# A change to a kernel

A Trainium2 kernel in raw Bass for eight cores. Each change is traced through the code before it is run; then its result is given, and at the end why.

## The inputs

From the reference program:

~~~python
kernel_name = 'mk_vit_tower_d2_tok_img1024_r4_b74220'
~~~

The reference program's inputs, by name, type and shape, before any split over the cores:

~~~text
x: float32 [16, 3, 96, 96]
L0_tok_W1: float32 [768, 256]
L0_tok_b1: float32 [256]
L0_tok_W2: float32 [256, 256]
L0_tok_b2: float32 [256]
L0_attn_qkv_w: float32 [256, 768]
L0_attn_qkv_b: float32 [768]
L0_attn_out_w: float32 [256, 256]
L0_attn_out_b: float32 [256]
L0_attn_w1: float32 [256, 1024]
L0_attn_b1: float32 [1024]
L0_attn_w2: float32 [1024, 256]
L0_attn_b2: float32 [256]
L0_attn_g1: float32 [256]
L0_attn_be1: float32 [256]
L0_attn_g2: float32 [256]
L0_attn_be2: float32 [256]
L0_ffn_shared_up: float32 [2, 128, 256]
L0_ffn_shared_down: float32 [2, 256, 128]
L0_ffn_routed_up: float32 [16, 128, 256]
L0_ffn_routed_down: float32 [16, 256, 128]
L0_ffn_router_w: float32 [16, 256]
L1_attn_Wq: float32 [256, 256]
L1_attn_bq: float32 [256]
L1_attn_Wk: float32 [256, 256]
L1_attn_bk: float32 [256]
L1_attn_Wv: float32 [256, 256]
L1_attn_bv: float32 [256]
L1_attn_Wo: float32 [256, 256]
L1_attn_bo: float32 [256]
L1_ffn_in_proj_w: float32 [4, 768, 256]
L1_ffn_in_proj_b: float32 [4, 768]
L1_ffn_out_proj_w: float32 [4, 256, 256]
L1_ffn_out_proj_b: float32 [4, 256]
L1_ffn_ln1_w: float32 [4, 256]
L1_ffn_ln1_b: float32 [4, 256]
L1_ffn_lin1_w: float32 [4, 1024, 256]
L1_ffn_lin1_b: float32 [4, 1024]
L1_ffn_lin2_w: float32 [4, 256, 1024]
L1_ffn_lin2_b: float32 [4, 256]
L1_ffn_ln2_w: float32 [4, 256]
L1_ffn_ln2_b: float32 [4, 256]
L1_ffn_gate_w: float32 [4, 256]
L1_ffn_gate_b: float32 [4]
~~~

## The kernel

This version passes the check below. Parts that the changes do not touch are left out, as marked.

~~~python
from contextlib import ExitStack
import numpy as np
import concourse.bass as bass
from concourse import mybir
F32 = mybir.dt.float32
ALU = mybir.AluOpType
ACT = mybir.ActivationFunctionType
AX = mybir.AxisListType
P = 128
CORES = 8
IMAGES = 16
IMG = IMAGES // CORES
TOK = 36
T = IMG * TOK
D = 256
C = D // P
HEADS = 16
HD = D // HEADS
PATCH = 768
KP = PATCH // P
FF = 1024
FB = FF // P
W1_PARTS = 3
KW = KP // W1_PARTS
BANK = 512
SHARED, ROUTED, TOPK = 2, 16, 4
MOE = SHARED + ROUTED
EXPERTS, TOP2 = 4, 2
LN_EPS = 1e-5
ATTN_EPS = 1e-6
ROW = 64
PADDED = TOK + ROW
HC = P // HD
HB = HC // 2
# ... lines 35 to 38 left out
UP_GROUPS = [(e, min(PER_BANK, MOE - e)) for e in range(0, MOE, PER_BANK)]
# ... lines 40 to 74 left out
    last = f"e{EXPERTS - 1}_qkv"
# ... lines 76 to 86 left out
GROUP = 4
SPAN = 5
HALVES = 2
# ... lines 90 to 92 left out
K_BLOCK = K_IDENT + P
K_HALF = K_BLOCK + P + HC
K_STACK = K_HALF + HB
K_IMAGE = K_STACK + D
K_FIRST = K_IMAGE + IMG
K_ROLE = K_FIRST + ROUTED
K_GROUP = K_ROLE + HEADS // 4
K_SHAPE = K_GROUP + GROUP
# ... lines 101 to 114 left out
def mix_places():
    first = np.zeros((P, 2, HALVES, IMG, 2, SPAN), np.float32)
# ... lines 117 to 125 left out
def build_tower(nc, patches, weights, biases, rows, residuals, router, gate, be2, constants, out):
# ... lines 127 to 129 left out
    with ExitStack() as ctx:
        def sb(name, shape):
            return ctx.enter_context(nc.sbuf_tensor(name, shape, F32))
        def sem(name):
            return ctx.enter_context(nc.semaphore(name))
        a_bank = [ctx.enter_context(nc.psum_tensor(f"a_bank{i}", [P, BANK], F32)) for i in range(3)]
        s_bank = ctx.enter_context(nc.psum_tensor("s_bank", [P, 2, BANK], F32))
        a_bank += [s_bank[:, 0], s_bank[:, 1]]
        f_bank = [ctx.enter_context(nc.psum_tensor(f"f_bank{i}", [P, BANK], F32)) for i in range(3)]
        w = sb("w", [P, held])
        kc = sb("kc", [P, K_SHAPE])
        bias = sb("bias", [P, nbias])
# ... lines 142 to 146 left out
        be2_rows = sb("be2_rows", [EXPERTS, D])
# ... lines 148 to 152 left out
        mv = sb("mv", [T, 2, 2])
        var_eps = sb("var_eps", [T, 2])
# ... lines 155 to 161 stand in the diff
        scratch = sb("scratch", [P, HEADS ** 3])
        taken = [0]
        def part(partitions, *shape):
            at = taken[0]
            taken[0] = at + int(np.prod(shape))
            assert taken[0] <= HEADS ** 3
            names = "abcd"[:len(shape)]
            return scratch[0:partitions, at:taken[0]].rearrange(
                f"p ({' '.join(names)}) -> p {' '.join(names)}", **dict(zip(names[1:], shape[1:])))
# ... lines 171 to 179 left out
        pick = sb("pick", [T, 4, ROUTED])
        top = sb("top", [T, 8])
        lim = sb("lim", [T, 1])
# ... lines 183 to 188 left out
        heads_o = part(P, QUERIES, HD)
        omask = part(P, HALF, GROUP, HD)
        omask_rest = part(P, GROUP, HD)
        share = part(P, HALF, GROUP)
        pe_prod = heads_prod[:, 0:SUMMED].rearrange("p a b d -> p (a b d)").rearrange("p (s a b) -> p s a b", a=SUMMED, b=HEADS)
        x_first = part(P, C, P)
# ... lines 195 to 201 stand in the diff
        xe = sb("xe", [T, D])
        xm = sb("xm", [P, C, IMG])
        xm_t = sb("xm_t", [P, C, IMG, TOK])
        lg = sb("lg", [T, 8])
        gw = sb("gw", [T, EXPERTS])
        gw_t = sb("gw_t", [EXPERTS, T])
# ... lines 208 to 217 left out
        def late_part(*shape, partitions=T):
            nonlocal late
            at, late = late, late + int(np.prod(shape))
            assert late <= late_end
            names = "abc"[:len(shape)]
            return w[0:partitions, at:late].rearrange(
                f"p ({' '.join(names)}) -> p {' '.join(names)}", **dict(zip(names[1:], shape[1:])))
# ... lines 225 to 238 stand in the diff
        x1 = sb("x1", [P, C, T])
        acc = sb("acc", [T, D])
        w_dma = {name: sem(f"{name}_dma") for name in source}
        patch_dma, ident_dma, shape_dma, bias_dma, row_dma, gates_dma = (
            sem(n) for n in ("patch_dma", "ident_dma", "shape_dma", "bias_dma", "row_dma", "gates_dma"))
        zeros_set, row_zero = sem("zeros_set"), sem("row_zero")
        first_row_zero, first_row_set = sem("first_row_zero"), sem("first_row_set")
        norm_centred, norm_ready, norm_ready_act = sem("norm_centred"), sem("norm_ready"), sem("norm_ready_act")
        norm_t_full, norm_t_ready = sem("norm_t_full"), sem("norm_t_ready")
        sum_full = sem("sum_full")
        up_full, hid_ready = sem("up_full"), sem("hid_ready")
        var_ready, rstd_ready = sem("var_ready"), sem("rstd_ready")
        residual_ready = sem("residual_ready")
        half_set, dve_step = sem("half_set"), sem("dve_step")
# ... lines 253 to 263 left out
        rest_out, dve_products, pe_sums = sem("rest_out"), sem("dve_products"), sem("pe_sums")
        q_copied, first_copied, pool_products = sem("q_copied"), sem("first_copied"), sem("pool_products")
        rest_ready, heads_full, heads_in, heads_exp, heads_out = (
            sem(n) for n in ("rest_ready", "heads_full", "heads_in", "heads_exp", "heads_out"))
        mix_full, mix_ready = sem("mix_full"), sem("mix_ready")
        stacked, pads_zero, x_ob_ready = sem("stacked"), sem("pads_zero"), sem("x_ob_ready")
        attn_taken, residual_dma, bias1_ready, x1_gained = (
            sem(n) for n in ("attn_taken", "residual_dma", "bias1_ready", "x1_gained"))
        means_ready, logits_full, gate_in, gate_exp, gate_ready = (
# ... lines 273 to 289 stand in the diff
        def weight(name, k, n, cols):
            at = place[name].start + k * n
            return w[:, at + cols.start:at + cols.stop]
        def bc(name, c):
            at = bcol[name][0] + c
# ... lines 295 to 306 stand in the diff
                return [a_bank[0], a_bank[4], a_bank[1], a_bank[3]][r // 2 % 4][0:T, D * (r % 2):D * (r % 2 + 1)]
            return [a_bank[3], f_bank[0]][r - (ROUTED - 2)][0:T, 0:D]
        rows_of = [slice(ROW * i, ROW * i + TOK) for i in range(IMG)]
        toks_of = [slice(TOK * i, TOK * (i + 1)) for i in range(IMG)]
        tokens = slice(0, T)
        class Tally:
            def __init__(self, eng):
                self.eng, self.n = eng, {}
            def more(self, s, by=1):
                self.n[s.name] = self.n.get(s.name, 0) + by
                self.eng.wait_ge(s, self.n[s.name])
        score_sums = a_bank[3][:, 0:SUMMED * HEADS].rearrange("p (a h) -> p a h", h=HEADS)
        value_sums = a_bank[1][:, 0:SUMMED * HD].rearrange("p (a d) -> p a d", d=HD)
        mixed = a_bank[0][:, 0:IMG * 2 * TOK]
# ... lines 321 to 326 stand in the diff
                sp.dma_start(w[:, place[name]], weights[:, source[name]]).then_inc(w_dma[name], 16)
            names = iter(source)
            for k in range(W1_PARTS):
                load(next(names))
            sp.dma_start(kc[:, K_IDENT:K_BLOCK], constants[:, K_IDENT:K_BLOCK]).then_inc(ident_dma, 16)
            for _ in range(2):
                load(next(names))
            sp.dma_start(kc[:, K_BLOCK:], constants[:, K_BLOCK:]).then_inc(shape_dma, 16)
# ... lines 335 to 353 left out
        def _(pool):
            t = Tally(pool)
            def root(n=0):
                t.more(var_ready)
                nc.gpsimd.tensor_tensor(rstd[:, n:n + 1], var_eps[:, n:n + 1], minus_half[:], ALU.pow
                                        ).then_inc(rstd_ready, 1)
# ... lines 360 to 379 left out
            nc.gpsimd.tensor_tensor(heads_prod[:, on_pool], q_sb[:, on_pool].unsqueeze(2).to_broadcast(cube),
                                    k_sb.unsqueeze(1).to_broadcast(cube), ALU.mult).then_inc(pool_products, 1)
            pool.wait_ge(first_copied, 2)
            pool.wait_ge(heads_exp, 1)
            nc.gpsimd.tensor_tensor(heads_prod[:, on_pool], hs[:, on_pool].unsqueeze(2).to_broadcast(cube),
                                    v_sb.unsqueeze(1).to_broadcast(cube), ALU.mult).then_inc(pool_products, 1)
            pool.wait_ge(residual_dma, 16)
            nc.gpsimd.tensor_tensor(bias1, bias1, bias2, ALU.add).then_inc(bias1_ready, 1)
            root()
            pool.wait_ge(norm_ready, 5)
# ... lines 390 to 408 stand in the diff
            def wait_weight(name):
                pe.wait_ge(w_dma[name], 16)
            def project(o, lhs, name, n, cols, kn=C, start=True, stop=True):
                for k in range(kn):
                    last = nc.tensor.matmul(o, lhs[:, k], weight(name, k, n, cols),
                                            start=start and k == 0, stop=stop and k == kn - 1)
                return last
            def transpose_tokens(o, src, n=C):
                for c in range(n):
                    last = nc.tensor.transpose(o[:, T * c:T * (c + 1)], src[:, P * c:P * (c + 1)], ident(tokens, T))
                return last
# ... lines 420 to 529 left out
            def moe_up(e):
                g, j = divmod(e, PER_BANK)
                _, n = UP_GROUPS[g]
# ... lines 533 to 541 left out
            def moe_down(e):
# ... lines 543 to 552 left out
                product = nc.tensor.matmul(total if r < 0 else routed_place(r), act_t[:, e],
# ... lines 554 to 621 left out
            def mix(n):
                first = TOK * n // (2 * GROUP)
# ... lines 624 to 643 left out
            project(total, xt, "l1_out", D, slice(0, D), start=False).then_inc(sum_full, 1)
# ... lines 645 to 653 stand in the diff
                    last = nc.tensor.matmul(a_bank[2][0:STACK * TOK, D * i:D * (i + 1)],
                                            xt3[:, IMG * k + i].rearrange("p s t -> p (s t)"),
                                            weight("e0_qkv", k, 3 * D, slice(2 * D, 3 * D)),
                                            start=k == 0, stop=k == C - 1)
# ... lines 658 to 674 stand in the diff
                    for i in range(IMG):
# ... lines 676 to 687 stand in the diff
                                               ident(slice(0, PADDED), PADDED))
                    if g in (3, len(STACKS) - 1):
# ... lines 690 to 696 stand in the diff
                        pe.wait_ge(p_t_ready, 2 * e + g // 4 + 1)
                    f = slice(HD * STACK_AT[g], HD * (STACK_AT[g] + n))
                    for i in range(IMG):
                        last = nc.tensor.matmul(a_bank[2][rows_of[i], f], pt[0:n * TOK, g, rows_of[i]],
                                                v_stack[0:n * TOK, i, f], start=True, stop=True)
                last.then_inc(o_full, 1)
# ... lines 703 to 826 stand in the diff
            a = nc.scalar
            act_e.dma_start(xp[:], patches).then_inc(patch_dma, 16)
            nc.scalar.preload_act_table_set("silu_and_others")
            act_e.dma_start(bias[:], biases).then_inc(bias_dma, 16)
            act_e.wait_ge(row_zero, 1)
            act_e.dma_start(row[0:1], rows.unsqueeze(0)).then_inc(row_dma, 16)
            def features(o, c):
                return o[:, T * c:T * (c + 1)]
# ... lines 835 to 888 left out
            act_e.wait_ge(heads_full, 1)
            a.activation(k_sb.rearrange("p a d -> p (a d)"), f_bank[1][:, 0:D], ACT.Copy).then_inc(first_copied, 1)
            act_e.wait_ge(heads_full, 4)
            a.activation(v_sb, f_bank[2][:, 0:D].rearrange("p (a d) -> p d a", d=HD), ACT.Copy).then_inc(first_copied, 1)
            for n, own in enumerate((not_on_pe, on_pe)):
                act_e.wait_ge(heads_in, n + 1)
                a.activation(hs[:, own], hs[:, own], ACT.Exp, scale=HD ** -0.5).then_inc(heads_exp, 1)
            act_e.wait_ge(mix_full, 1)
# ... lines 897 to 908 stand in the diff
            def probs_t(e):
                act_e.wait_ge(p_t_full, 2 * e + 1)
                a.activation(pt[:, 0:4].rearrange("p g q -> p (g q)"), a_bank[0][0:STACK * TOK, 0:4 * PADDED], ACT.Copy
                             ).then_inc(p_t_ready, 1)
                act_e.wait_ge(p_t_full, 2 * e + 2)
                m = STACKS[-1] * TOK
                a.activation(pt[0:m, 4:].rearrange("p g q -> p (g q)"), a_bank[1][0:m, 0:2 * PADDED], ACT.Copy
                             ).then_inc(p_t_ready, 1)
# ... lines 917 to 987 stand in the diff
            v = nc.vector
            done = [0]
            def step(ins):
                done[0] += 1
                ins.then_inc(dve_step, 1)
                dve.wait_ge(dve_step, done[0])
            def variance(src, n=0):
                step(v.bn_stats(stats[:], src))
                step(v.bn_aggr(mv[:, n], stats[:]))
                v.tensor_scalar(var_eps[:, n:n + 1], mv[:, n, 1:2], LN_EPS, None, ALU.add).then_inc(var_ready, 1)
            def normalised(src, dst):
                t.more(rstd_ready)
                return v.tensor_scalar(dst, src, mv[:, 0, 0:1], rstd[:, 0:1], ALU.subtract, ALU.mult)
# ... lines 1001 to 1012 left out
            def select(values, least, first, count, ne, work):
                above, equal, nth = work[:, 0, 0:ne], work[:, 1, 0:ne], work[:, 2, 0:ne]
                step(v.tensor_scalar(above, values, least, None, ALU.is_gt))
                step(v.tensor_scalar(equal, values, least, None, ALU.is_equal))
                step(v.tensor_reduce(lim[:], above, AX.X, ALU.add))
                step(v.tensor_tensor_scan(nth, first, equal, 0.0, ALU.mult, ALU.add))
                step(v.tensor_scalar(nth, nth, lim[:, 0:1], None, ALU.add))
                step(v.scalar_tensor_tensor(nth, nth, float(count), equal, ALU.is_le, ALU.mult))
                step(v.tensor_tensor(above, above, nth, ALU.add))
                return above
# ... lines 1023 to 1077 left out
            keep = select(probs[:], top[:, TOPK - 1:TOPK], kc[tokens, K_FIRST:K_FIRST + ROUTED], TOPK, ROUTED, pick)
# ... lines 1079 to 1165 left out
            def values(e):
                m = STACK * TOK
                if e == 0:
                    dve.wait_ge(ev_full, 1)
# ... lines 1170 to 1173 left out
                    copies = v_copies
                v.tensor_tensor(v_stack[:], copies,
# ... lines 1176 to 1186 stand in the diff
                s4 = s_bank[0:PADDED, :, 0:C * HB * TOK].rearrange("p b (n k) -> p b n k", k=TOK)
                m3 = mx[:].rearrange("p (b n) -> p b n", b=2)
                step(v.tensor_reduce(m3, s4, AX.X, ALU.max))
                v.tensor_tensor(ex[:].rearrange("p (b n) k -> p b n k", b=2), s4,
                                m3.unsqueeze(3).to_broadcast([PADDED, 2, C * HB, TOK]), ALU.subtract
                                ).then_inc(scores_in, 1)
            def sums(e):
                dve.wait_ge(exp_ready, e + 1)
                step(v.tensor_reduce(mx[:], ex[:], AX.X, ALU.add))
                step(v.reciprocal(mx[:], mx[:]))
            def normalise_out(e):
                dve.wait_ge(o_full, e + 1)
                for r in rows_of:
# ... lines 1200 to 1239 stand in the diff
                else:
                    dve.wait_ge(acc_ready, e)
# ... lines 1242 to 1279 stand in the diff
def head_columns(order):
    return np.concatenate([np.arange(HD * n, HD * (n + 1)) for n in order])
def kernel(**inputs):
# ... lines 1283 to 1310 left out
    source, _, _, _ = weight_pieces()
    bcol, _ = bias_columns()
# ... lines 1313 to 1336 left out
~~~

## The check

Each version is built for the chip and then run in the instruction-level simulator with its race detector on. The run must end, and the outputs must be finite and agree with the reference within bounds. A version can fail by a data race, a semaphore race, a deadlock, NaN or inf, wrong values, a read of memory that it has not written, or a refusal by the build. The simulator fills memory that was never written with NaN and refuses most reads of bytes that still belong to an earlier tile. The race detector takes semaphore waits and drains, with what follows from them, as order. Queue order serves between TensorE's matmuls and transposes, except in the row-tile case below; on another engine it does not order a compute instruction's write after an earlier compute instruction's read, whatever the distance. It also counts as data races, when nothing orders them, two engines on one PSUM bank and 32-partition quadrant, reads included; two matmuls from different row tiles of one tiling mode into one bank and quadrant; and two Pool instructions in which different Q7 cores both read or both write the same 16 partitions, the cores being counted from each operand's start partition. A wait on an engine's compute instruction covers its earlier compute instructions. Most reads of SBUF or PSUM bytes last written under another tensor's name are refused, padding included.

## Change 1, to the kernel above

~~~diff
--- before.py
+++ after.py
@@ -155,7 +155,6 @@
         minus_half = sb("minus_half", [T, 1])
         rstd = sb("rstd", [T, 2])
         xt = sb("xt", [P, C, T])
-        ut = sb("ut", [T, FF])
         hid = sb("hid", [P, FB, T])
         qk = sb("qk", [T, 2 * D])
         den = sb("den", [PADDED, HEADS])
@@ -195,7 +194,7 @@
         x_rest = part(P, C, P)
         taken[0] = 0
         xt3 = part(P, C * IMG, STACK, TOK)
-        kx = part(P, C, HB, T)
+        kx = [part(P, C, HB, T) for _ in range(EXPERTS - 1)]
         v_stack = part(STACK * TOK, IMG, D)
         ex = part(PADDED, HEADS, TOK)
         pt = part(STACK * TOK, len(STACKS), PADDED)
@@ -225,14 +224,16 @@
         res_rows = early_part(5, EXPERTS, D)
         out_b, gain1, bias1, bias2, gain2 = (res_rows[:, i] for i in range(5))
         x_ob = early_part(EXPERTS, D)
-        x1_b = late_part(D)
+        x1_b = [late_part(D) for _ in range(2)]
+        kx.append(late_part(C, HB, T, partitions=P))
+        kt = late_part(EXPERTS, C, T, partitions=P)
         attn_sum = late_part(D)
         ffn_sum = late_part(D)
         v_tok = late_part(D)
         v_copies = late_part(IMG, D, partitions=STACK * TOK)
         k_sb = late_part(HEADS, HD, partitions=P)
         v_sb = late_part(HD, HEADS, partitions=P)
-        qt = sb("qt", [P, C, PADDED])
+        qt = sb("qt", [P, EXPERTS, C, PADDED])
         mx = sb("mx", [PADDED, HEADS])
         on = sb("on", [PADDED, D])
         ot = sb("ot", [P, C, T])
@@ -273,17 +274,15 @@
             sem(n) for n in ("means_ready", "logits_full", "gate_in", "gate_exp", "gate_ready"))
         gate_t_full, gate_t_ready, base_full, base_ready = (
             sem(n) for n in ("gate_t_full", "gate_t_ready", "base_full", "base_ready"))
-        first_k_full, first_k_copied = sem("first_k_full"), sem("first_k_copied")
-        eqk_full, eqk_copied, ev_full, ev_ready = (sem(n) for n in ("eqk_full", "eqk_copied", "ev_full", "ev_ready"))
+        ek_full, eq_full, ev_full, ev_ready = (sem(n) for n in ("ek_full", "eq_full", "ev_full", "ev_ready"))
         ev_copied, ev_dma = sem("ev_copied"), sem("ev_dma")
-        eqk_t_full, q_ready, k_ready = sem("eqk_t_full"), sem("q_ready"), sem("k_ready")
+        k_copied, q_ready, k_ready = sem("k_copied"), sem("q_ready"), sem("k_ready")
         scores_full, scores_in, exp_ready, p_t_full, p_t_ready = (
             sem(n) for n in ("scores_full", "scores_in", "exp_ready", "p_t_full", "p_t_ready"))
         o_full, o_ready, o_t_full, o_t_ready = (sem(n) for n in ("o_full", "o_ready", "o_t_full", "o_t_ready"))
         attn_full, z1_ready, z1_t_full, x1_ready, x1_b_ready = (
             sem(n) for n in ("attn_full", "z1_ready", "z1_t_full", "x1_ready", "x1_b_ready"))
-        eup_full, eup_copied, eup_t_full, relu_act, relu_dve = (
-            sem(n) for n in ("eup_full", "eup_copied", "eup_t_full", "relu_act", "relu_dve"))
+        eup_full, relu_ready = sem("eup_full"), sem("relu_ready")
         gain2_gated, ffn_full, ffn_taken, ffn_centred, acc_ready, out_dma = (
             sem(n) for n in ("gain2_gated", "ffn_full", "ffn_taken", "ffn_centred", "acc_ready", "out_dma"))
         block = ctx.enter_context(nc.Block())
@@ -295,12 +294,14 @@
             return bias[:, at:at + 1]
         def ident(r, n):
             return kc[r.start:r.stop, K_IDENT + r.start:K_IDENT + r.start + n]
-        def qk_banks(e):
-            return (f_bank[1], f_bank[0], f_bank[2]) if e == 1 else (a_bank[0], a_bank[1], a_bank[3])
-        def up_banks(e):
-            if e + 1 < EXPERTS:
-                return f_bank[0:2], (f_bank[2], f_bank[0])
-            return (a_bank[0], a_bank[2]), (f_bank[2], a_bank[1])
+        def k_place(e):
+            return [a_bank[3], f_bank[1], f_bank[2], a_bank[4]][e][:, 0:C * T]
+        def q_place(e):
+            return a_bank[1][:, 0:C * T] if e == 0 else [f_bank[1], f_bank[2], a_bank[4]][e - 1][:, C * T:2 * C * T]
+        def up_place(j):
+            return [f_bank[0], f_bank[2]][j % 2][:, 0:T]
+        def down_place(e):
+            return (f_bank[1] if e + 1 < EXPERTS else a_bank[2])[0:T, 0:D]
         ffn_bank = [f_bank[1], a_bank[0], f_bank[2], f_bank[0]]
         def routed_place(r):
             if r < ROUTED - 2:
@@ -321,6 +322,9 @@
         on_pe, not_on_pe = slice(0, SUMMED), slice(SUMMED, QUERIES)
         on_pool = slice(SUMMED, HALF)
         rstd_of_norm = [1, 3, 4, 5, 6]
+        first_root = rstd_of_norm[-1] + 1
+        rstd_of_attn = [first_root + n for n in (0, 1, 3, 5)]
+        rstd_of_ffn = [first_root + n for n in (2, 4, 6, 7)]
         @block.sync
         def _(sp):
             def load(name):
@@ -390,19 +394,38 @@
             pool.wait_ge(norm_ready_act, 5)
             for e in range(EXPERTS):
                 nc.gpsimd.tensor_tensor(x_ob[:, e], z[:], out_b[:, e], ALU.add).then_inc(x_ob_ready, 1)
-            root()
-            for e in range(EXPERTS):
+            def keys(e):
+                pool.wait_ge(k_copied, e)
+                for c in range(C):
+                    nc.gpsimd.tensor_tensor(kx[e][:, c], kt[:, e, c].unsqueeze(1).to_broadcast([P, HB, T]),
+                                            kc[:, K_HALF:K_STACK].unsqueeze(2).to_broadcast([P, HB, T]), ALU.mult
+                                            ).then_inc(k_ready, 1)
+            def residual1(e):
                 pool.wait_ge(z1_ready, e + 1)
-                nc.gpsimd.tensor_tensor(x1_b, z[:], gain1[:, e], ALU.mult).then_inc(x1_gained, 1)
+                nc.gpsimd.tensor_tensor(x1_b[e % 2], z[:], gain1[:, e], ALU.mult).then_inc(x1_gained, 1)
                 pool.wait_ge(x1_gained, e + 1)
                 pool.wait_ge(bias1_ready, 1)
-                nc.gpsimd.tensor_tensor(x1_b, x1_b, bias1[:, e], ALU.add).then_inc(x1_b_ready, 1)
+                nc.gpsimd.tensor_tensor(x1_b[e % 2], x1_b[e % 2], bias1[:, e], ALU.add).then_inc(x1_b_ready, 1)
+            def gain2_gate(e):
                 pool.wait_ge(gate_ready, 1)
                 nc.gpsimd.tensor_tensor(gain2[:, e], gain2[:, e], gw[:, e:e + 1].to_broadcast([T, D]), ALU.mult
                                         ).then_inc(gain2_gated, 1)
-                if e + 1 < EXPERTS:
-                    root()
+            keys(1)
+            root()
+            keys(2)
+            residual1(0)
+            keys(3)
+            gain2_gate(0)
+            root()
+            residual1(1)
+            gain2_gate(1)
+            for e in range(EXPERTS - 2):
                 root(1)
+                root()
+                residual1(e + 2)
+                gain2_gate(e + 2)
+            root(1)
+            root(1)
         @block.tensor
         def _(pe):
             t = Tally(pe)
@@ -645,9 +668,17 @@
             stay_warm(f_bank[0], "norm4")
             norm_transposed()
             t.more(norm_t_ready, C)
-            def project_qk(e):
+            def project_qk(e, first=0, stop=2 * C):
                 wait_weight(f"e{e}_qkv")
-                project(qk_banks(e)[0][0:T, :], xt, f"e{e}_qkv", 3 * D, slice(0, 2 * D)).then_inc(eqk_full, 1)
+                for j in range(first, stop):
+                    is_q, c = divmod(j, C)
+                    o = [k_place, q_place][is_q](e)[:, T * c:T * (c + 1)]
+                    f = D * (1 - is_q) + P * c
+                    for k in range(C):
+                        last = nc.tensor.matmul(o, weight(f"e{e}_qkv", k, 3 * D, slice(f, f + P)), xt[:, k],
+                                                start=k == 0, stop=k == C - 1)
+                    if c == C - 1:
+                        last.then_inc([ek_full, eq_full][is_q], 1)
             def project_first_v(i):
                 pe.wait_ge(stacked, 1)
                 for k in range(C):
@@ -658,17 +689,16 @@
                 if i == IMG - 1:
                     last.then_inc(ev_full, 1)
             def project_v(e):
+                pe.wait_ge(o_ready, IMG * e)
                 project(a_bank[2][0:T, 0:D], xt, f"e{e}_qkv", 3 * D, slice(2 * D, 3 * D)).then_inc(ev_full, 1)
-            def transpose_qk(e):
-                pe.wait_ge(eqk_copied, e + 1)
-                _, q_t, k_t = qk_banks(e)
-                transpose_tokens(k_t, qk[:, D:]).then_inc(eqk_t_full, 1)
-                transpose_tokens(q_t, qk).then_inc(eqk_t_full, 1)
             def scores(e):
                 if e == 0:
                     pe.wait_ge(pads_zero, 2)
                 else:
-                    pe.wait_ge(attn_taken, e)
+                    pe.wait_ge(scores_in, e)
+                if e == 2:
+                    pe.wait_ge(k_copied, 3)
+                    pe.wait_ge(q_ready, C * EXPERTS)
                 pe.wait_ge(k_ready, C * (e + 1))
                 for c in range(C):
                     pe.wait_ge(q_ready, C * e + c + 1)
@@ -676,12 +706,15 @@
                         for b in range(2):
                             r = slice(P // 2 * b, P // 2 * (b + 1))
                             last = nc.tensor.matmul(s_bank[ROW * i:ROW * (i + 1), b, HB * TOK * c:HB * TOK * (c + 1)],
-                                                    qt[r, c, TOK * i:TOK * i + ROW], kx[r, c, :, toks_of[i]],
+                                                    qt[r, e, c, TOK * i:TOK * i + ROW], kx[e][r, c, :, toks_of[i]],
                                                     start=True, stop=True)
                             if c == C - 1 and i == IMG - 1:
                                 last.then_inc(scores_full, 1)
             def transpose_probs(e):
                 pe.wait_ge(exp_ready, e + 1)
+                if e:
+                    pe.wait_ge(attn_taken, e)
+                    pe.wait_ge(o_t_ready, C * e)
                 for g, n in enumerate(STACKS):
                     o = a_bank[g // 4][0:n * TOK, PADDED * (g % 4):PADDED * (g % 4 + 1)]
                     last = nc.tensor.transpose(o, ex[:, STACK_AT[g]:STACK_AT[g] + n].rearrange("p n k -> p (n k)"),
@@ -690,7 +723,7 @@
                         last.then_inc(p_t_full, 1)
             def probs_values(e):
                 pe.wait_ge(ev_ready, e + 1)
-                if e == 1:
+                if e == 2:
                     pe.wait_ge(base_ready, 1)
                 for g, n in enumerate(STACKS):
                     if g in (0, 4):
@@ -703,124 +736,124 @@
             def transpose_out(e):
                 pe.wait_ge(o_ready, IMG * (e + 1))
                 for c in range(C):
-                    last = nc.tensor.transpose(a_bank[3][:, PADDED * c:PADDED * (c + 1)], on[:, P * c:P * (c + 1)],
+                    last = nc.tensor.transpose(a_bank[1][:, PADDED * c:PADDED * (c + 1)], on[:, P * c:P * (c + 1)],
                                                ident(slice(0, PADDED), PADDED))
                 last.then_inc(o_t_full, 1)
             def project_out(e):
                 wait_weight(f"e{e}_out")
-                o, last = a_bank[4][0:T, 0:D], e == EXPERTS - 1
-                if last:
-                    nc.tensor.matmul(o, ident(tokens, T), x_ob[:, e], start=True, stop=False)
+                o = a_bank[0][0:T, 0:D]
                 for k in range(C):
                     pe.wait_ge(o_t_ready, C * e + k + 1)
                     product = nc.tensor.matmul(o, ot[:, k], weight(f"e{e}_out", k, D, slice(0, D)),
-                                               start=k == 0 and not last, stop=k == C - 1)
+                                               start=k == 0, stop=k == C - 1)
                 product.then_inc(attn_full, 1)
             def transpose_z1(e):
+                if e + 1 < EXPERTS:
+                    pe.wait_ge(p_t_ready, 2 * (e + 1) + 1)
                 pe.wait_ge(z1_ready, e + 1)
-                transpose_tokens(f_bank[2], z).then_inc(z1_t_full, 1)
-            def up(e, b, first=0, stop=C):
+                transpose_tokens(a_bank[0], z).then_inc(z1_t_full, 1)
+            def up(e, j):
                 wait_weight(f"e{e}_up")
-                if b and 0 < e < EXPERTS - 1:
+                if FB * e + j >= 2:
+                    pe.wait_ge(relu_ready, FB * e + j - 1)
+                elif j == 0:
+                    pe.wait_ge(gate_in, 1)
+                else:
+                    pe.wait_ge(k_copied, 2)
+                    pe.wait_ge(q_ready, C * 3)
+                for k in range(C):
+                    pe.wait_ge(x1_ready, C * e + k + 1)
+                    product = nc.tensor.matmul(up_place(j), weight(f"e{e}_up", k, FF, slice(P * j, P * (j + 1))), x1[:, k],
+                                               start=k == 0, stop=k == C - 1)
+                product.then_inc(eup_full, 1)
+            def down(e, j):
+                wait_weight(f"e{e}_down")
+                o, last = down_place(e), e == EXPERTS - 1
+                if j == 0 and last:
+                    pe.wait_ge(o_ready, IMG * EXPERTS)
+                    pe.wait_ge(x1_b_ready, EXPERTS)
+                    nc.tensor.matmul(o, ident(tokens, T), x1_b[e % 2], start=True, stop=False)
+                elif j == 0 and e:
                     pe.wait_ge(ffn_taken, e)
-                for k in range(first, stop):
-                    pe.wait_ge(x1_ready, C * e + k + 1)
-                    product = nc.tensor.matmul(up_banks(e)[0][b][0:T, :], x1[:, k],
-                                               weight(f"e{e}_up", k, FF, slice(BANK * b, BANK * (b + 1))),
-                                               start=k == 0, stop=k == C - 1)
-                if stop == C:
-                    product.then_inc(eup_full, 1)
-            def transpose_up(e, b):
-                pe.wait_ge(eup_copied, 2 * e + b + 1)
-                transpose_tokens(up_banks(e)[1][b], ut[:, BANK * b:], FB // 2).then_inc(eup_t_full, 1)
-            def down(e, first, stop):
-                wait_weight(f"e{e}_down")
-                o, last = f_bank[1][0:T, 0:D], e == EXPERTS - 1
-                for k in range(first, stop):
-                    pe.wait_ge([relu_dve, relu_act][k // (FB // 2)], FB // 2 * e + k % (FB // 2) + 1)
-                    product = nc.tensor.matmul(o, hid[:, k], weight(f"e{e}_down", k, D, slice(0, D)),
-                                               start=k == 0 and not last, stop=k == FB - 1)
-                if stop == FB:
+                pe.wait_ge(relu_ready, FB * e + j + 1)
+                product = nc.tensor.matmul(o, hid[:, j], weight(f"e{e}_down", j, D, slice(0, D)),
+                                           start=j == 0 and not last, stop=j == FB - 1)
+                if j == FB - 1:
                     product.then_inc(ffn_full, 1)
-            def finish_attention(n, e):
-                if n + 1 < EXPERTS:
-                    down(e, 0, 3)
-                    transpose_out(n)
-                    if n + 2 < EXPERTS:
-                        project_qk(n + 2)
-                    else:
-                        project_v(n + 1)
-                    project_out(n)
-                    if n + 2 < EXPERTS:
-                        project_v(n + 1)
-                    transpose_qk(n + 1)
-                    down(e, 3, FB)
-                    transpose_z1(n)
-                    scores(n + 1)
-                else:
-                    down(e, 0, 2)
-                    transpose_out(n)
-                    project_out(n)
-                    down(e, 2, FB - 1)
-                    transpose_z1(n)
-                    down(e, FB - 1, FB)
-            wait_weight("e0_qkv")
-            project(f_bank[2][0:T, 0:D], xt, "e0_qkv", 3 * D, slice(D, 2 * D)).then_inc(first_k_full, 1)
-            project(qk_banks(0)[0][0:T, 0:D], xt, "e0_qkv", 3 * D, slice(0, D)).then_inc(eqk_full, 1)
-            pe.wait_ge(first_k_copied, 1)
-            transpose_tokens(qk_banks(0)[2], qk[:, D:]).then_inc(eqk_t_full, 1)
+            def gates_transposed():
+                pe.wait_ge(ev_copied, 2)
+                pe.wait_ge(gate_ready, 1)
+                nc.tensor.transpose(a_bank[2][0:EXPERTS, 0:T], gw[:], ident(tokens, T)).then_inc(gate_t_full, 1)
+            def gated_bias():
+                pe.wait_ge(gates_dma, 16 * 3)
+                pe.wait_ge(gate_t_ready, 1)
+                nc.tensor.matmul(a_bank[2][0:T, 0:D], gw_t[:], be2_rows[:], start=True, stop=True).then_inc(base_full, 1)
+            project_qk(0)
+            project_first_v(0)
             add_bias(f_bank[0][0:T, 0:EXPERTS], "gate_b")
             pe.wait_ge(means_ready, 1)
             for c in range(C):
                 last = nc.tensor.matmul(f_bank[0][0:T, 0:EXPERTS], xm_t[:, c].rearrange("p i t -> p (i t)"), gt[:, c],
                                         start=False, stop=c == C - 1)
             last.then_inc(logits_full, 1)
-            pe.wait_ge(eqk_copied, 1)
-            transpose_tokens(qk_banks(0)[1], qk).then_inc(eqk_t_full, 1)
-            project_first_v(0)
             scores(0)
+            project_qk(1)
             project_first_v(1)
-            project_qk(1)
             transpose_probs(0)
+            project_qk(2, 0, 1)
             probs_values(0)
-            pe.wait_ge(gate_in, 1)
-            transpose_qk(1)
+            scores(1)
+            project_qk(2, 1, 2)
             transpose_out(0)
             project_v(1)
             project_out(0)
-            project_qk(2)
-            scores(1)
+            project_qk(2, 2, 4)
+            pe.wait_ge(scores_in, 2)
+            project_qk(3, 0, 1)
+            transpose_probs(1)
+            project_qk(3, 1, 3)
             transpose_z1(0)
-            pe.wait_ge(ev_copied, 1)
-            pe.wait_ge(residual_ready, 5)
-            base = a_bank[2][0:T, 0:D]
-            nc.tensor.matmul(base, ident(tokens, T), h[:], start=True, stop=False)
+            project_qk(3, 3, 4)
             for e in range(EXPERTS):
                 n = e + 1
+                if n < EXPERTS:
+                    probs_values(n)
                 up(e, 0)
+                if e:
+                    down(e - 1, FB - 2)
+                up(e, 1)
+                if e:
+                    down(e - 1, FB - 1)
+                if n + 1 < EXPERTS:
+                    scores(n + 1)
+                up(e, 2)
+                if n < EXPERTS:
+                    transpose_out(n)
+                down(e, 0)
+                up(e, 3)
+                down(e, 1)
+                if n + 1 < EXPERTS:
+                    project_v(n + 1)
+                if n < EXPERTS:
+                    project_out(n)
+                up(e, 4)
+                down(e, 2)
                 if e == 0:
-                    pe.wait_ge(eqk_copied, 3)
-                    pe.wait_ge(gate_ready, 1)
-                    nc.tensor.transpose(a_bank[0][0:EXPERTS, 0:T], gw[:], ident(tokens, T)).then_inc(gate_t_full, 1)
+                    gates_transposed()
+                up(e, 5)
+                down(e, 3)
+                if e == 0:
+                    gated_bias()
+                up(e, 6)
+                down(e, 4)
+                if n + 1 < EXPERTS:
+                    transpose_probs(n + 1)
+                up(e, 7)
+                down(e, 5)
                 if n < EXPERTS:
-                    up(e, 1)
-                    if e == 0:
-                        pe.wait_ge(gate_t_ready, 1)
-                        nc.tensor.matmul(base, gw_t[:], be2_rows[:], start=False, stop=True).then_inc(base_full, 1)
-                    transpose_probs(n)
-                    transpose_up(e, 0)
-                    transpose_up(e, 1)
-                    probs_values(n)
-                    finish_attention(n, e)
-                else:
-                    up(e, 1, 0, 1)
-                    transpose_up(e, 0)
-                    up(e, 1, 1, C)
-                    pe.wait_ge(x1_b_ready, e + 1)
-                    nc.tensor.matmul(f_bank[1][0:T, 0:D], ident(tokens, T), x1_b, start=True, stop=False)
-                    down(e, 0, 1)
-                    transpose_up(e, 1)
-                    down(e, 1, FB)
+                    transpose_z1(n)
+            for j in range(FB - 2, FB):
+                down(EXPERTS - 1, j)
         @block.scalar
         def _(act_e):
             t = Tally(act_e)
@@ -897,12 +930,17 @@
             a.activation(xt[:], mixed.rearrange("p (m c) -> p c m", c=C), ACT.Copy).then_inc(mix_ready, 1)
             norm_taken()
             def queries(e):
-                act_e.wait_ge(eqk_t_full, 2 * e + 2)
+                act_e.wait_ge(eq_full, e + 1)
                 if e == 0:
                     act_e.wait_ge(pads_zero, 2)
                 for c in range(C):
-                    a.activation(qt[:, c, 0:T], features(qk_banks(e)[1], c), ACT.Identity, bias=bc(f"e{e}_bq", c)
+                    a.activation(qt[:, e, c, 0:T], features(q_place(e), c), ACT.Identity, bias=bc(f"e{e}_bq", c)
                                  ).then_inc(q_ready, 1)
+            def keys(e):
+                act_e.wait_ge(eq_full, e + 1)
+                for c in range(C):
+                    k = a.activation(kt[:, e, c], features(k_place(e), c), ACT.Identity, bias=bc(f"e{e}_bk", c))
+                k.then_inc(k_copied, 1)
             def exponentials(e):
                 act_e.wait_ge(scores_in, e + 1)
                 a.activation(ex[:], ex[:], ACT.Exp, scale=HD ** -0.5).then_inc(exp_ready, 1)
@@ -917,71 +955,62 @@
             def outputs_t(e):
                 act_e.wait_ge(o_t_full, e + 1)
                 for c in range(C):
-                    o_t = a_bank[3][:, PADDED * c:PADDED * c + ROW * IMG].rearrange("p (i r) -> p i r", r=ROW)[:, :, 0:TOK]
+                    o_t = a_bank[1][:, PADDED * c:PADDED * c + ROW * IMG].rearrange("p (i r) -> p i r", r=ROW)[:, :, 0:TOK]
                     a.activation(ot[:, c].rearrange("p (i t) -> p i t", t=TOK), o_t, ACT.Identity,
                                  bias=bc(f"e{e}_bv", c)).then_inc(o_t_ready, 1)
             def affine1(e):
                 act_e.wait_ge(z1_t_full, e + 1)
                 for c in range(C):
-                    a.activation(x1[:, c], features(f_bank[2], c), ACT.Identity, scale=bc(f"e{e}_g1", c),
+                    a.activation(x1[:, c], features(a_bank[0], c), ACT.Identity, scale=bc(f"e{e}_g1", c),
                                  bias=bc(f"e{e}_be1", c)).then_inc(x1_ready, 1)
-            def copy_qk(e):
-                act_e.wait_ge(eqk_full, e + 1)
-                act_e.wait_ge(eqk_t_full, 2 * e)
-                a.activation(qk[:], qk_banks(e)[0][0:T, :], ACT.Copy).then_inc(eqk_copied, 1)
             def copy_v(e):
                 act_e.wait_ge(ev_full, e + 1)
                 if e > 1:
                     act_e.wait_ge(ev_dma, 16 * IMG * STACK * (e - 1))
                 a.activation(v_tok, a_bank[2][0:T, 0:D], ACT.Copy).then_inc(ev_copied, 1)
-            def up_copy(e, b):
-                act_e.wait_ge(eup_full, 2 * e + b + 1)
-                a.activation(ut[:, BANK * b:BANK * (b + 1)], up_banks(e)[0][b][0:T, :], ACT.Copy
-                             ).then_inc(eup_copied, 1)
-            def relus(e):
-                act_e.wait_ge(eup_t_full, 2 * e + 2)
-                for j in range(FB // 2):
-                    a.activation(hid[:, FB // 2 + j], features(up_banks(e)[1][1], j), ACT.Relu, bias=bc(f"e{e}_b1", FB // 2 + j)
-                                 ).then_inc(relu_act, 1)
-            def finish_attention(n):
-                outputs_t(n)
-                if n + 1 < EXPERTS:
-                    copy_v(n + 1)
-                    queries(n + 1)
-                if n + 2 < EXPERTS:
-                    copy_qk(n + 2)
-                affine1(n)
-            act_e.wait_ge(eqk_full, 1)
-            a.activation(qk[:, 0:D], qk_banks(0)[0][0:T, 0:D], ACT.Copy).then_inc(eqk_copied, 1)
+            def relu(e, j):
+                act_e.wait_ge(eup_full, FB * e + j + 1)
+                a.activation(hid[:, j], up_place(j), ACT.Relu, bias=bc(f"e{e}_b1", j)).then_inc(relu_ready, 1)
             queries(0)
             exponentials(0)
+            keys(1)
             probs_t(0)
-            copy_qk(1)
+            queries(1)
             act_e.wait_ge(gate_in, 1)
             a.activation(gw[:], gw[:], ACT.Exp).then_inc(gate_exp, 1)
-            act_e.wait_ge(scores_full, 2)
-            queries(1)
             outputs_t(0)
             copy_v(1)
+            exponentials(1)
+            keys(2)
+            probs_t(1)
+            queries(2)
             affine1(0)
-            copy_qk(2)
             for e in range(EXPERTS):
                 n = e + 1
+                relu(e, 0)
+                if e == 0:
+                    keys(3)
+                relu(e, 1)
+                if e == 0:
+                    queries(3)
+                relu(e, 2)
                 if n < EXPERTS:
-                    exponentials(n)
-                up_copy(e, 0)
+                    outputs_t(n)
+                relu(e, 3)
+                if n + 1 < EXPERTS:
+                    exponentials(n + 1)
+                    copy_v(n + 1)
+                relu(e, 4)
                 if e == 0:
                     act_e.wait_ge(gate_t_full, 1)
-                    a.activation(gw_t[:], a_bank[0][0:EXPERTS, 0:T], ACT.Copy).then_inc(gate_t_ready, 1)
-                up_copy(e, 1)
-                if e == 0:
-                    act_e.wait_ge(base_full, 1)
-                    a.activation(acc[:], a_bank[2][0:T, 0:D], ACT.Copy).then_inc(base_ready, 1)
+                    a.activation(gw_t[:], a_bank[2][0:EXPERTS, 0:T], ACT.Copy).then_inc(gate_t_ready, 1)
+                relu(e, 5)
+                relu(e, 6)
+                if n + 1 < EXPERTS:
+                    probs_t(n + 1)
+                relu(e, 7)
                 if n < EXPERTS:
-                    probs_t(n)
-                relus(e)
-                if n < EXPERTS:
-                    finish_attention(n)
+                    affine1(n)
         @block.vector
         def _(dve):
             t = Tally(dve)
@@ -1176,11 +1205,10 @@
                                 kc[0:m, K_STACK:K_IMAGE].unsqueeze(1).to_broadcast([m, IMG, D]), ALU.mult
                                 ).then_inc(ev_ready, 1)
             def keys(e):
-                dve.wait_ge(eqk_t_full, 2 * e + 1)
+                dve.wait_ge(ek_full, e + 1)
                 for c in range(C):
-                    kt = qk_banks(e)[2][:, T * c:T * (c + 1)]
-                    v.scalar_tensor_tensor(kx[:, c], kt.unsqueeze(1).to_broadcast([P, HB, T]), bc(f"e{e}_bk", c),
-                                           kc[:, K_HALF:K_STACK].unsqueeze(2).to_broadcast([P, HB, T]),
+                    v.scalar_tensor_tensor(kx[e][:, c], k_place(e)[:, T * c:T * (c + 1)].unsqueeze(1).to_broadcast([P, HB, T]),
+                                           bc(f"e{e}_bk", c), kc[:, K_HALF:K_STACK].unsqueeze(2).to_broadcast([P, HB, T]),
                                            ALU.add, ALU.mult).then_inc(k_ready, 1)
             def shift_scores(e):
                 dve.wait_ge(scores_full, 2 * (e + 1))
@@ -1200,40 +1228,31 @@
                     v.tensor_tensor(on[r].rearrange("p (n d) -> p n d", d=HD),
                                     a_bank[2][r, 0:D].rearrange("p (n d) -> p n d", d=HD),
                                     mx[r].unsqueeze(2).to_broadcast([TOK, HEADS, HD]), ALU.mult).then_inc(o_ready, 1)
-            def relus(e):
-                dve.wait_ge(eup_t_full, 2 * e + 1)
-                for j in range(FB // 2):
-                    v.tensor_scalar(hid[:, j], up_banks(e)[1][0][:, T * j:T * (j + 1)], bc(f"e{e}_b1", j),
-                                    0.0, ALU.add, ALU.max).then_inc(relu_dve, 1)
-            def norms(n, e=None):
-                if n < EXPERTS:
-                    dve.wait_ge(attn_full, n + 1)
-                    dve.wait_ge(x_ob_ready, n + 1)
-                    attn = attn_sum if n + 1 < EXPERTS else a_bank[4][0:T, 0:D]
-                    if n + 1 < EXPERTS:
-                        v.tensor_tensor(attn_sum, a_bank[4][0:T, 0:D], x_ob[:, n], ALU.add).then_inc(attn_taken, 1)
-                        dve.wait_ge(attn_taken, n + 1)
-                    variance(attn)
-                    if e is not None and n + 1 < EXPERTS:
-                        keys(n + 1)
-                    if n:
-                        dve.wait_ge(x1_b_ready, n)
-                    else:
-                        dve.wait_ge(x_ob_ready, EXPERTS)
-                    normalised(attn, z[:]).then_inc(z1_ready, 1)
-                if e is not None:
-                    dve.wait_ge(ffn_full, e + 1)
-                    ffn = ffn_sum if e + 1 < EXPERTS else f_bank[1][0:T, 0:D]
-                    if e + 1 < EXPERTS:
-                        dve.wait_ge(x1_b_ready, e + 1)
-                        v.tensor_tensor(ffn_sum, f_bank[1][0:T, 0:D], x1_b, ALU.add).then_inc(ffn_taken, 1)
-                        dve.wait_ge(ffn_taken, e + 1)
-                    variance(ffn, 1)
-                    dve.wait_ge(gain2_gated, e + 1)
-                    v.scalar_tensor_tensor(xe[:], ffn, mv[:, 1, 0:1], gain2[:, e], ALU.subtract, ALU.mult
-                                           ).then_inc(ffn_centred, 1)
+            def attn_norm(n):
+                dve.wait_ge(attn_full, n + 1)
+                dve.wait_ge(x_ob_ready, EXPERTS)
+                v.tensor_tensor(attn_sum, a_bank[0][0:T, 0:D], x_ob[:, n], ALU.add).then_inc(attn_taken, 1)
+                dve.wait_ge(attn_taken, n + 1)
+                variance(attn_sum)
+            def attn_normalised(n):
+                dve.wait_ge(rstd_ready, rstd_of_attn[n])
+                if n:
+                    dve.wait_ge(x1_b_ready, n)
+                v.tensor_scalar(z[:], attn_sum, mv[:, 0, 0:1], rstd[:, 0:1], ALU.subtract, ALU.mult).then_inc(z1_ready, 1)
+            def ffn_norm(e):
+                dve.wait_ge(ffn_full, e + 1)
+                ffn = ffn_sum if e + 1 < EXPERTS else down_place(e)
+                if e + 1 < EXPERTS:
+                    dve.wait_ge(x1_b_ready, e + 1)
+                    v.tensor_tensor(ffn_sum, down_place(e), x1_b[e % 2], ALU.add).then_inc(ffn_taken, 1)
+                    dve.wait_ge(ffn_taken, e + 1)
+                variance(ffn, 1)
             def accumulate(e):
-                t.more(rstd_ready)
+                ffn = ffn_sum if e + 1 < EXPERTS else down_place(e)
+                dve.wait_ge(gain2_gated, e + 1)
+                v.scalar_tensor_tensor(xe[:], ffn, mv[:, 1, 0:1], gain2[:, e], ALU.subtract, ALU.mult
+                                       ).then_inc(ffn_centred, 1)
+                dve.wait_ge(rstd_ready, rstd_of_ffn[e])
                 dve.wait_ge(ffn_centred, e + 1)
                 if e == 0:
                     dve.wait_ge(base_ready, 1)
@@ -1242,38 +1261,48 @@
                 v.scalar_tensor_tensor(acc[:], xe[:], rstd[:, 1:2], acc[:], ALU.mult, ALU.add).then_inc(acc_ready, 1)
             dve.wait_ge(pads_zero, 2)
             v.memset(lg[:], -3e38)
-            dve.wait_ge(first_k_full, 1)
-            v.tensor_copy(qk[:, D:], f_bank[2][0:T, 0:D]).then_inc(first_k_copied, 1)
             keys(0)
             shift_scores(0)
             values(0)
+            sums(0)
             dve.wait_ge(logits_full, 1)
             step(v.tensor_copy(lg[:, 0:EXPERTS], f_bank[0][0:T, 0:EXPERTS]))
             step(v.max(top[:], lg[:]))
             v.tensor_scalar(gw[:], lg[:, 0:EXPERTS], top[:, 0:1], None, ALU.subtract).then_inc(gate_in, 1)
-            sums(0)
             normalise_out(0)
-            keys(1)
-            keep = select(lg[:, 0:EXPERTS], top[:, TOP2 - 1:TOP2], kc[tokens, K_FIRST:K_FIRST + EXPERTS], TOP2, EXPERTS, pick)
-            norms(0)
             shift_scores(1)
-            dve.wait_ge(gate_exp, 1)
-            step(v.tensor_reduce(lim[:], gw[:], AX.X, ALU.add))
-            step(v.reciprocal(lim[:], lim[:]))
-            v.scalar_tensor_tensor(gw[:], gw[:], lim[:, 0:1], keep, ALU.mult, ALU.mult).then_inc(gate_ready, 1)
-            dve.wait_ge(gate_ready, 1)
+            attn_norm(0)
+            attn_normalised(0)
+            sums(1)
+            values(1)
             for e in range(EXPERTS):
                 n = e + 1
                 if n < EXPERTS:
-                    sums(n)
-                    values(n)
-                relus(e)
-                if n < EXPERTS:
                     normalise_out(n)
-                norms(n, e)
+                if e:
+                    ffn_norm(e - 1)
+                else:
+                    keep = select(lg[:, 0:EXPERTS], top[:, TOP2 - 1:TOP2], kc[tokens, K_FIRST:K_FIRST + EXPERTS], TOP2,
+                                  EXPERTS, pick)
+                    dve.wait_ge(gate_exp, 1)
+                    step(v.tensor_reduce(lim[:], gw[:], AX.X, ALU.add))
+                    step(v.reciprocal(lim[:], lim[:]))
+                    v.scalar_tensor_tensor(gw[:], gw[:], lim[:, 0:1], keep, ALU.mult, ALU.mult).then_inc(gate_ready, 1)
                 if n + 1 < EXPERTS:
                     shift_scores(n + 1)
-                accumulate(e)
+                if e:
+                    accumulate(e - 1)
+                if n < EXPERTS:
+                    attn_norm(n)
+                    attn_normalised(n)
+                if e == 0:
+                    dve.wait_ge(base_full, 1)
+                    v.tensor_tensor(acc[:], a_bank[2][0:T, 0:D], h[:], ALU.add).then_inc(base_ready, 1)
+                if n + 1 < EXPERTS:
+                    values(n + 1)
+                    sums(n + 1)
+            ffn_norm(EXPERTS - 1)
+            accumulate(EXPERTS - 1)
 def chunks(w):
     k = w.shape[0] // P
     return w.reshape(k, P, -1).transpose(1, 0, 2).reshape(P, -1)
~~~

### Trace

1. The diff in order.
 - `ut` is removed. `kx` becomes three scratch parts plus one late part. `x1_b` is doubled and `kt` is added in `w`. `qt` gains an expert axis.
 - Semaphores are renamed: `ek_full`, `eq_full`, `k_copied`, `relu_ready`. New places `k_place`, `q_place`, `up_place`, `down_place` use f_bank 0 to 2 and a_bank 1 to 4. Root numbers `rstd_of_attn` and `rstd_of_ffn` are added.
 - Pool gets `keys`, `residual1`, `gain2_gate` and a new order of roots.
 - PE projects q and k already transposed, interleaves `up` and `down`, and moves the gate bias.
 - ACT gets `keys`, `relu` and a new order.
 - DVE has `norms` split into `attn_norm`, `attn_normalised` and `ffn_norm`, a new prelude order, and base plus `h`.

2. Space. The sizes are HB = 4, T = 72 and C = 2, so one kx is 2·4·72 = 576 floats. P = 128 allows three heads of 36 tokens per stack, giving STACK = 3 and six stacks. The scratch total is 432 + 3·576 + 512 + 576 + 600 = 3848, against 4096. As tensors, `ut` frees 1024 floats and `qt` adds 600. The late region grows by 256 + 576 + 576, and its end is in unprinted lines guarded by an assert. The `qt` pad memset is also unprinted, so no verdict rests on it.

3. Do the root numbers match? rstd_of_attn = 7, 8, 10, 12 and rstd_of_ffn = 9, 11, 13, 14. The Pool order after the sixth root is 0, 0, then (1, 0) twice, then 1, 1. The DVE variances run attn0, attn1, ffn0, attn2, ffn1, attn3, ffn2, ffn3. The two lists agree, column by column.

4. Can `k_ready` be met by the wrong increments? DVE `keys(0)` gives 2 and Pool `keys(1)` gives the next 2. Pool waits `k_copied` 1, which ACT gives after `exponentials(0)`. That needs `scores(0)`, which itself waited for 2. The order is fixed.

5. Bank a_bank[2], first trips to last.
 - `project_v(1)` waits `o_ready` 2. `probs_values(1)` waits `ev_ready` 2. `project_v(2)` waits 4.
 - `gates_transposed` waits `ev_copied` 2, and `gated_bias` waits `gate_t_ready`.
 - `probs_values(2)` waits `base_ready`. `down(3, 0)` waits `o_ready` 8.
 - Every reader is drained before the next writer.

6. Banks a0 and a1. `transpose_probs(1)` waits `attn_taken` 1 and `o_t_ready` 2. `transpose_z1(0)` waits `p_t_ready` 3. `project_out(1)` follows `up(0, j)`, which waited for `x1_ready`. For a4, `project_qk(3, 0, 1)` comes after `pe.wait_ge(scores_in, 2)`, and `scores(2)` waits `k_copied` 3 and `q_ready` 8. No collision appears.

7. Banks f0 to f2 and `hid`. `up(e, j)` waits `relu_ready` 8e+j−1, which is exactly the relu two places back. `up(0, 0)` waits `gate_in` and `up(0, 1)` waits `q_ready` 6. `relu(1, 6)` overwrites hid[6] after `eup_full` 15, and `down(0, 6)` was queued before `up(1, 1)`. `down(1, 0)` waits `ffn_taken` 1, whose DVE work needs only `probs_values(2)` and `down(0, 7)`, both earlier on PE. No cycle is seen there.

8. Double-buffered `x1_b`. `residual1(2)` rewrites slot 0 after `z1_ready` 3, and `attn_normalised(2)` follows `ffn_norm(0)` on DVE, so the read is covered. `z` is rewritten after `x1_b_ready` and after `attn_full`, which lies behind `transpose_z1` on PE.

9. DVE against itself. The check states that DVE queue order does not order a write after an earlier read, so each reused SBUF buffer needs a wait. `xe` is rewritten in `accumulate(e)` before its `acc_ready` wait. Is that open? The steps in `ffn_norm(e)` for e = 2 and 3 follow the previous accumulate and cover it. For e = 1, `ffn_norm(1)` steps after `accumulate(0)`. This is closed.

10. `mx` next. Its readers are the two `normalise_out` instructions: `mx[r].unsqueeze(2)...ALU.mult).then_inc(o_ready, 1)`. Its next writer is in `shift_scores`: `step(v.tensor_reduce(m3, s4, AX.X, ALU.max))`, where m3 is a view of `mx`.
 - In the loop at e = 0, the steps of `select` stand between `normalise_out(1)` and `shift_scores(2)`.
 - At e = 1, the steps of `ffn_norm(0)` stand between `normalise_out(2)` and `shift_scores(3)`.
 - At e = 2, `shift_scores` is skipped for n + 1 = 4 anyway, since 4 < 4 is false.

11. The prelude is `normalise_out(0)` and directly `shift_scores(1)`. The removed lines had `keys(1)`, `select(...)` and `norms(0)` there, and their steps waited on DVE instructions later than the reads. Now the only wait between is `dve.wait_ge(scores_full, 4)`. Does that wait follow `o_ready` 2 by any route?
 - `scores(1)` waits `scores_in` 1, which DVE gave before `normalise_out(0)`.
 - It waits `k_ready` 4, from Pool `keys(1)`, from `k_copied` 1, from ACT after `exponentials(0)`. No `o_ready` is in that chain.
 - It waits `q_ready` 4, from ACT `queries(1)` after `probs_t(0)`, which needs `p_t_full` 2 only.
 - PE work queued before `scores(1)` ends with `probs_values(0)`, waiting `ev_ready` 1 and `p_t_ready` 2. The first PE wait on `o_ready` is in `transpose_out(0)` or `project_v(1)`, both queued after `scores(1)`.

12. So nothing orders the write of `mx` (100 rows, 16 columns) after the reads of rows 0–35 and 64–99 in `normalise_out(0)`. The `step` wait comes after the reduce, not before. The Trainium skill's VectorE page says the per-op DRAIN is a start-to-start gap and not a data-visibility fence. That supports not counting it, and the detector's stated rule does not count queue order for write after read.

13. The same spot for `ex`: `shift_scores(1)` rewrites it after `o_full` 1, which covers PE's transposes, and the DVE read in `sums(0)` was stepped. Only `mx` is exposed. `on` is rewritten in later trips after waits that cover `transpose_out`, since `project_out` and `attn_full` come first.

14. Weighing. The counts, banks and slots close, and no deadlock turned up in the early trips. The write of `mx` in the first `shift_scores(1)` has no ordering after the reads of `normalise_out(0)`, and this holds on every schedule because program order places them so. The values would likely still be right, but the race detector should report two unordered accesses to SBUF. The forecast is a data race on `mx`.

Verdict before the run: it fails with a data race (chance of passing: 8 in 100).

### Result

The version failed with a data race.

~~~text
RaceCondition: Single-core race (core 0)
WRITE(mx) without proper synchronization with prior op READ(mx) which is DVE instruction #113, but this WRITE is only synchronized with DVE instructions through #111.
Prior Instruction I-1711 : DVE TensorTensor wait:S[o_full]>=1 out=[dt.float32@on_set:[[256, 36], [1, 256]]] in=[dt.float32@a_bank2_set:[[512, 36], [1, 256]], dt.float32@mx_set:[[16, 36], [1, 16], [0, 16]]] op=AluOpType.mult  update:S[o_ready]++1
Current Instruction I-1714 : DVE TensorReduce wait:S[scores_full]>=4 out=[dt.float32@mx_set:[[16, 100], [1, 16]]] in=[dt.float32@s_bank_set:[[1024, 100], [512, 2], [36, 8], [1, 36]]] op=AluOpType.max axis=AxisListType.X  update:S[dve_step]++1
~~~

## Trying a fix

Steps 11 and 12 found this fault: I-1714, the reduce of `shift_scores(1)`, overwrites `mx` while #113, an `o_ready` multiply of `normalise_out(0)`, may still read it; DVE order is proven only through #111. The write needs `o_ready` 2, so `shift_scores` is where the wait belongs.

~~~diff
--- before.py
+++ after.py
@@ -1213,4 +1213,6 @@
             def shift_scores(e):
                 dve.wait_ge(scores_full, 2 * (e + 1))
+                if e:
+                    dve.wait_ge(o_ready, IMG * e)
                 s4 = s_bank[0:PADDED, :, 0:C * HB * TOK].rearrange("p b (n k) -> p b n k", k=TOK)
                 m3 = mx[:].rearrange("p (b n) -> p b n", b=2)
~~~

`normalise_out(e - 1)` always precedes `shift_scores(e)` on DVE and brings `o_ready` to IMG * e, so the counts 2, 4 and 6 are reachable without another engine and cover both reads of `mx`. No space or bank moves. The remaining risk is a second fault behind the first, in the reordered roots, the late parts in `w` or the left-out memset of the `qt` pads; the printed orderings appear closed. Chance of passing: 82 in 100.

The patched version passed the check.

The run confirms the repair: with `o_ready` awaited before the reduce, the check passes, though the patched version was not run on a chip. It cures the fault and keeps the change's new order of work. The forecast's "without another engine" is wrong taken literally: `normalise_out` itself waits `o_full` from PE. The added wait brings in no further dependence on another engine, since that wait already stands earlier on DVE. For counts 4 and 6, earlier `step` waits already gave the order. The end of `normalise_out` would serve equally.

## Why change 1 failed

The rule comes from the check's text: on DVE, queue order does not order a write after an earlier read. Before the change, the `step` waits of `select(...)` and `norms(0)` stood between the reads and the write. Harm on a chip is unclear: the VectorE page measures stale read-after-write on one engine, which is not this case of a write after a read.

The trace in hindsight. The forecast was right. Steps 11 and 12 decided it: no path from `o_ready` 2 reaches the `mx` write, which the message confirms.

Step 7 is false where it says the DVE work behind `ffn_taken` 1 "needs only `probs_values(2)` and `down(0, 7)`". `ffn_norm(0)` also runs `dve.wait_ge(x1_b_ready, e + 1)`, which is `x1_b_ready` 1 from `residual1(0)` on Pool.

Step 10 is incomplete where it gives the two `normalise_out` instructions as the readers of `mx`. The subtraction in `shift_scores` reads it through `m3`, and the reciprocal in `sums` reads it too. Those reads are ordered before the next write, by `exp_ready` (which follows `scores_in`) and by `step`, so the forecast does not change.

The late region's end in step 2 and the hidden pad memset of `qt` rested on left-out lines. The patched version's pass settles them for the check, along with the bank and root counts and the worry over deadlock.

To carry over. When work on an engine other than TensorE is reordered, check for each reused buffer which wait or drain between its earlier reads and its next write covers those reads. A wait on the engine's own semaphore serves a compute reader if it counts the reader or a later compute instruction of that engine. When a compute reader and the writer are on one engine, a wait on another engine helps only if that engine, directly or through others, waited on the reader or on a later compute instruction of the reader's engine.
